# Overlapping the last batch-norm column of layer 0 with the turn back to node-major and the first layer norms

A Trainium2 kernel in raw Bass, reviewed for correctness before it was run.

## The reference

~~~python
import numpy as np
import jax
import jax.numpy as jnp
def _softmax(x, axis=-1):
    return jax.nn.softmax(x, axis=axis)
def _gelu(x):
    return jax.nn.gelu(x, approximate=True)
def _silu(x):
    return jax.nn.silu(x)
def _sigmoid(x):
    return jax.nn.sigmoid(x)
def _layernorm(x, axis=-1, eps=1e-05):
    m = jnp.mean(x, axis=axis, keepdims=True)
    v = jnp.var(x, axis=axis, keepdims=True)
    return (x - m) / jnp.sqrt(v + eps)
def _scatter_add(tgt, idx, src, axis=0):
    return tgt.at[idx].add(src)
def _segment_sum(src, seg, n):
    return jax.ops.segment_sum(src, seg, n)
kernel_name = 'mk_gnn_resnorm_d2_gnn_r8_bdb2ae'
def setup_inputs(seed: int=0):
    np.random.seed(seed)
    _w = jnp.asarray
    def _rec_inputs():
        import jax
        import jax.numpy as jnp
        _gk = jax.random.key(seed)
        x = -0.0002117 + 1 * jax.random.normal(jax.random.fold_in(_gk, 1), (1250, 512), jnp.float32)
        _s = jax.random.randint(jax.random.fold_in(_gk, 2), (10000,), 0, 1250, jnp.int32)
        _d = jax.random.randint(jax.random.fold_in(_gk, 3), (10000,), 0, 1250, jnp.int32)
        _loop = jnp.arange(1250, dtype=jnp.int32)
        src = jnp.concatenate([_s, _d, _loop])
        dst = jnp.concatenate([_d, _s, _loop])
        _o = jnp.argsort(dst, stable=True)
        src = src[_o]
        dst = dst[_o]
        edge_attr_128 = 0.000283511 + 1.00007 * jax.random.normal(jax.random.fold_in(_gk, 11), (21250, 128), jnp.float32)
        edge_attr_64 = -5.3897e-05 + 0.999841 * jax.random.normal(jax.random.fold_in(_gk, 12), (21250, 64), jnp.float32)
        return (x, src, dst, edge_attr_128, edge_attr_64)
    x, src, dst, edge_attr_128, edge_attr_64 = _rec_inputs()
    def _L0_gnn_setup():
        import jax, jax.numpy as jnp
        import numpy as np
        N, E, H, ED = (6250, 50000, 512, 64)
        BN_EPS = 1e-05
        def _bn(h, g, b):
            mu = jnp.mean(h, axis=0)
            var = jnp.mean(jnp.square(h - mu), axis=0)
            return (h - mu) * jax.lax.rsqrt(var + BN_EPS) * g + b
        key = jax.random.key(seed)
        ks = jax.random.split(key, 8)
        s = lambda d: 1.0 / np.sqrt(d)
        return {'x': jax.random.normal(ks[0], (N, H), jnp.float32), 'edge_attr': jax.random.normal(ks[1], (E, ED), jnp.float32), 'edge_index': jax.random.randint(ks[2], (2, E), 0, N, jnp.int32), 'W_e': jax.random.normal(ks[3], (ED, H), jnp.float32) * s(ED), 'b_e': jnp.zeros((H,), jnp.float32), 'W1': jax.random.normal(ks[4], (H, 2 * H), jnp.float32) * s(H), 'b1': jnp.zeros((2 * H,), jnp.float32), 'g1': jnp.ones((2 * H,), jnp.float32), 'beta1': jnp.zeros((2 * H,), jnp.float32), 'W2': jax.random.normal(ks[5], (2 * H, H), jnp.float32) * s(2 * H), 'b2': jnp.zeros((H,), jnp.float32), 'g2': jnp.ones((H,), jnp.float32), 'beta2': jnp.zeros((H,), jnp.float32), 'eps': jnp.zeros((), jnp.float32)}
    _L0_gnn_all = _L0_gnn_setup()
    _L0_gnn_in = {k: v for k, v in _L0_gnn_all.items() if k in ('W_e', 'b_e', 'W1', 'b1', 'g1', 'beta1', 'W2', 'b2', 'g2', 'beta2', 'eps')}
    del _L0_gnn_all
    def _L1_gnn_setup():
        import jax, jax.numpy as jnp
        import numpy as np
        N, E = (1250, 18750)
        HD, ED = (512, 128)
        BN_EPS = 1e-05
        key = jax.random.key(seed)
        ks = jax.random.split(key, 16)
        s = 0.02
        return {'h': jax.random.normal(ks[0], (N, HD), jnp.float32), 'edge_index': jax.random.randint(ks[1], (2, E), 0, N, jnp.int32), 'edge_attr': jax.random.normal(ks[2], (E, ED), jnp.float32), 'W1': jax.random.normal(ks[3], (HD, HD + ED), jnp.float32) * s, 'b1': jnp.zeros((HD,), jnp.float32), 'W2': jax.random.normal(ks[4], (HD, HD), jnp.float32) * s, 'b2': jnp.zeros((HD,), jnp.float32), 'W_ih': jax.random.normal(ks[5], (3 * HD, HD), jnp.float32) * s, 'W_hh': jax.random.normal(ks[6], (3 * HD, HD), jnp.float32) * s, 'b_ih': jnp.zeros((3 * HD,), jnp.float32), 'b_hh': jnp.zeros((3 * HD,), jnp.float32), 'gamma': jnp.ones((HD,), jnp.float32), 'beta': jnp.zeros((HD,), jnp.float32), 'run_mean': jnp.zeros((HD,), jnp.float32), 'run_var': jnp.ones((HD,), jnp.float32)}
    _L1_gnn_all = _L1_gnn_setup()
    _L1_gnn_in = {k: v for k, v in _L1_gnn_all.items() if k in ('W1', 'b1', 'W2', 'b2', 'W_ih', 'W_hh', 'b_ih', 'b_hh', 'gamma', 'beta', 'run_mean', 'run_var')}
    del _L1_gnn_all
    return {'x': x, 'src': src, 'dst': dst, 'edge_attr_128': edge_attr_128, 'edge_attr_64': edge_attr_64, 'L0_gnn_W_e': _L0_gnn_in['W_e'], 'L0_gnn_b_e': _L0_gnn_in['b_e'], 'L0_gnn_W1': _L0_gnn_in['W1'], 'L0_gnn_b1': _L0_gnn_in['b1'], 'L0_gnn_g1': _L0_gnn_in['g1'], 'L0_gnn_beta1': _L0_gnn_in['beta1'], 'L0_gnn_W2': _L0_gnn_in['W2'], 'L0_gnn_b2': _L0_gnn_in['b2'], 'L0_gnn_g2': _L0_gnn_in['g2'], 'L0_gnn_beta2': _L0_gnn_in['beta2'], 'L0_gnn_eps': _L0_gnn_in['eps'], 'L1_gnn_W1': _L1_gnn_in['W1'], 'L1_gnn_b1': _L1_gnn_in['b1'], 'L1_gnn_W2': _L1_gnn_in['W2'], 'L1_gnn_b2': _L1_gnn_in['b2'], 'L1_gnn_W_ih': _L1_gnn_in['W_ih'], 'L1_gnn_W_hh': _L1_gnn_in['W_hh'], 'L1_gnn_b_ih': _L1_gnn_in['b_ih'], 'L1_gnn_b_hh': _L1_gnn_in['b_hh'], 'L1_gnn_gamma': _L1_gnn_in['gamma'], 'L1_gnn_beta': _L1_gnn_in['beta'], 'L1_gnn_run_mean': _L1_gnn_in['run_mean'], 'L1_gnn_run_var': _L1_gnn_in['run_var']}
def reference(x, src, dst, edge_attr_128, edge_attr_64, L0_gnn_W_e, L0_gnn_b_e, L0_gnn_W1, L0_gnn_b1, L0_gnn_g1, L0_gnn_beta1, L0_gnn_W2, L0_gnn_b2, L0_gnn_g2, L0_gnn_beta2, L0_gnn_eps, L1_gnn_W1, L1_gnn_b1, L1_gnn_W2, L1_gnn_b2, L1_gnn_W_ih, L1_gnn_W_hh, L1_gnn_b_ih, L1_gnn_b_hh, L1_gnn_gamma, L1_gnn_beta, L1_gnn_run_mean, L1_gnn_run_var):
    import jax
    import jax.numpy as jnp
    def _L0_gnn_ref(x, edge_attr, edge_index, W_e, b_e, W1, b1, g1, beta1, W2, b2, g2, beta2, eps):
        import jax, jax.numpy as jnp
        import numpy as np
        N, E, H, ED = (6250, 50000, 512, 64)
        BN_EPS = 1e-05
        def _bn(h, g, b):
            mu = jnp.mean(h, axis=0)
            var = jnp.mean(jnp.square(h - mu), axis=0)
            return (h - mu) * jax.lax.rsqrt(var + BN_EPS) * g + b
        src, dst = (edge_index[0], edge_index[1])
        msg = jax.nn.relu(x[src] + edge_attr @ W_e + b_e)
        aggr = jax.ops.segment_sum(msg, dst, num_segments=x.shape[0])
        h = (1.0 + eps) * x + aggr
        h = jax.nn.silu(_bn(h @ W1 + b1, g1, beta1))
        h = h @ W2 + b2
        return jax.nn.silu(_bn(h, g2, beta2))
    def _L1_gnn_ref(h, edge_index, edge_attr, W1, b1, W2, b2, W_ih, W_hh, b_ih, b_hh, gamma, beta, run_mean, run_var):
        import jax, jax.numpy as jnp
        import numpy as np
        N, E = (1250, 18750)
        HD, ED = (512, 128)
        BN_EPS = 1e-05
        src, dst = (edge_index[0], edge_index[1])
        m_in = jnp.concatenate([h[src], edge_attr], axis=1)
        m = jax.nn.relu(m_in @ W1.T + b1) @ W2.T + b2
        agg = jax.ops.segment_sum(m, dst, num_segments=h.shape[0])
        gi = agg @ W_ih.T + b_ih
        gh = h @ W_hh.T + b_hh
        i_r, i_z, i_n = jnp.split(gi, 3, axis=1)
        h_r, h_z, h_n = jnp.split(gh, 3, axis=1)
        r = jax.nn.sigmoid(i_r + h_r)
        z = jax.nn.sigmoid(i_z + h_z)
        n = jnp.tanh(i_n + r * h_n)
        h_new = (1.0 - z) * n + z * h
        bn = gamma * (h_new - run_mean) * jax.lax.rsqrt(run_var + BN_EPS) + beta
        return h + bn
    edge_index = jnp.stack([src, dst])
    x = _layernorm(x + _L0_gnn_ref(x, edge_attr_64, edge_index, L0_gnn_W_e, L0_gnn_b_e, L0_gnn_W1, L0_gnn_b1, L0_gnn_g1, L0_gnn_beta1, L0_gnn_W2, L0_gnn_b2, L0_gnn_g2, L0_gnn_beta2, L0_gnn_eps), axis=-1)
    x = _layernorm(x + _L1_gnn_ref(x, edge_index, edge_attr_128, L1_gnn_W1, L1_gnn_b1, L1_gnn_W2, L1_gnn_b2, L1_gnn_W_ih, L1_gnn_W_hh, L1_gnn_b_ih, L1_gnn_b_hh, L1_gnn_gamma, L1_gnn_beta, L1_gnn_run_mean, L1_gnn_run_var), axis=-1)
    return x
_drawn_inputs = setup_inputs
def setup_inputs(seed=0):
    import zlib
    import numpy as np
    out = dict(_drawn_inputs(seed))
    spreads = {'L0_gnn_b_e': (0.0, 0.1),
     'L0_gnn_b1': (0.0, 0.8),
     'L0_gnn_g1': (1.0, 0.2),
     'L0_gnn_beta1': (0.0, 0.1),
     'L0_gnn_b2': (0.0, 0.8),
     'L0_gnn_g2': (1.0, 0.2),
     'L0_gnn_beta2': (0.0, 0.1),
     'L1_gnn_b1': (0.0, 0.1),
     'L1_gnn_b2': (0.0, 0.1),
     'L1_gnn_b_ih': (0.0, 0.456),
     'L1_gnn_b_hh': (0.0, 0.613),
     'L1_gnn_gamma': (1.0, 0.2),
     'L1_gnn_beta': (0.0, 0.1),
     'L1_gnn_run_mean': (0.0, 0.1),
     'L1_gnn_run_var': (1.0, 0.575)}
    factors = {}
    for name, (base, spread) in spreads.items():
        noise = np.random.default_rng([zlib.crc32(name.encode()), seed]).standard_normal(out[name].shape)
        drawn = base * np.exp(spread * noise) if base else spread * noise
        out[name] = jnp.asarray(drawn.astype(out[name].dtype))
    for name, factor in factors.items():
        out[name] = (out[name] * factor).astype(out[name].dtype)
    return out
~~~

## The kernel before

This version passed the check below.

Parts that the change does not touch are left out, as marked.

~~~python
from contextlib import ExitStack
import concourse.bass as bass
from concourse import mybir
F32 = mybir.dt.float32
F32R = mybir.dt.float32r
I32 = mybir.dt.int32
ALU = mybir.AluOpType
ACT = mybir.ActivationFunctionType
P = 128
N, E, D = 1250, 21250, 512
ED0, ED1 = 64, 128
H0 = 2 * D
EPS = 1e-5
KD = D // P
KH = H0 // P
GROUP = 12
TILES = -(-E // P)
GROUPS = -(-TILES // GROUP)
CHUNK = 4
CHUNKS = -(-TILES // CHUNK)
STEPS = -(-TILES // 2)
BLOCKS = -(-N // P)
RAW, ADD_BANKS, PLACE_BANKS, MSG, HOT, RING = 14, 2, 3, 6, 3, 3
SUM_LAG = 2
TURN_X = 3
BE_HI, BE_LO, WITH_BE = 64, 96, 97
COPY_AFTER, TURN_AFTER, ADD_AFTER = 0, 1, 1
FIN = 4
XB = 2
XQ = BLOCKS // XB
NODE_CHUNKS = [(0, 4 * P), (4 * P, 3 * P), (7 * P, N - 7 * P)]
COLS = {}
for _name, _k in (("b1", KH), ("g1", KH), ("beta1", KH), ("b2", KD), ("g2", KD), ("beta2", KD),
                  ("b_ih", 3 * KD), ("b_hh", 3 * KD), ("gamma", KD), ("beta", KD),
                  ("run_mean", KD), ("run_var", KD), ("eps", 1)):
    COLS[_name] = (sum(w for _, w in COLS.values()), _k)
NCOLS = sum(w for _, w in COLS.values())
KB = 1024
def rows_in(block):
    return min(P, N - block * P)
def blocks_of(q):
    at, w = NODE_CHUNKS[q]
    return range(at // P, -(-(at + w) // P))
def gnn_program(nc, x, src, dst, attr0, attr1, W_e, b_e, W1, W2, V1h, V1e, v_b1, V2, v_b2, Wg, cols, out):
    with ExitStack() as ctx:
        base = -(-nc.sbuf_base // 64) * 64
        A0 = base + 10 * KB + KB // 2
# ... lines 48 to 50 left out
        def sem(name):
            return ctx.enter_context(nc.semaphore(name))
        def psum(name, shape):
            return ctx.enter_context(nc.psum_tensor(name, shape, F32))
        small = [base]
        def keep(name, width, dt=F32, parts=P):
            t = at(name, [parts, width], dt, small[0])
            small[0] += -(-width * 4 // 64) * 64
            assert small[0] <= A0, name
            return t
        src_sb = keep("src_sb", TILES, I32)
        dst_i = keep("dst_i", TILES, I32)
        dst_f = keep("dst_f", TILES)
        in_window = keep("in_window", TILES)
        dst_left = keep("dst_left", TILES)
        iota_f = keep("iota_f", P)
        ident = keep("ident", P)
        ones = keep("ones", P)
        ones_r = keep("ones_r", 2, F32R)
        col = keep("col", NCOLS)
        stats = keep("stats", 2 * 18)
        moments = keep("moments", 2 * 4)
        minus_half = keep("minus_half", KD)
        one_eps = keep("one_eps", 1)
        gate_bias = keep("gate_bias", 2 * KD)
        bn_scale = keep("bn_scale", KD)
        bn_bias = keep("bn_bias", KD)
        base_sb = keep("base_sb", GROUPS)
        base_i = keep("base_i", GROUPS, I32)
        left_n = keep("left_n", 4)
        any_left = keep("any_left", 1, I32)
        lf_idx = keep("lf_idx", 1, I32)
        lf_dst = keep("lf_dst", 1)
        ones_row = keep("ones_row", P, F32R, 1)
        v_b2_hl = keep("v_b2_hl", D, F32R)
        def vec(name, k=0):
            return col[:, COLS[name][0] + k:COLS[name][0] + k + 1]
        W1_hi = at("W1_hi", [P, KD, H0], F32R, A0)
# ... lines 89 to 158 left out
        table_dram = nc.dram_tensor("table_dram", [N, D], F32).ap()
# ... lines 160 to 165 left out
        start_bank = bank[7]
        last_bank = [bank[b] for b in (5, 4, 6, 7, 0, 1, 2, 3, 0, 1)]
        misc = bank[7]
        lf_bank = bank[0]
        src_in, dst_in, we_in, cols_in, w1_in, w2_in = map(
            sem, ("src_in", "dst_in", "we_in", "cols_in", "w1_in", "w2_in"))
        x_in_done = [sem(f"x_in_done{q}") for q in range(XQ)]
        pool_consts, dst_ready, base_ready, base_copied = map(sem, ("pool_consts", "dst_ready", "base_ready", "base_copied"))
        left_ready, left_counted, flag_ready = map(sem, ("left_ready", "left_counted", "flag_ready"))
        eps_ready, x_turned, agg_start, agg_zero = map(sem, ("eps_ready", "x_turned", "agg_start", "agg_zero"))
        we_split, w1_split, w2_split = map(sem, ("we_split", "w1_split", "w2_split"))
        agg_done, agg_high, agg_low = ([sem(f"{n}{L}") for L in range(2)] for n in ("agg_done", "agg_high", "agg_low"))
        mlp_mm, mlp_out, silu_done, s_split = map(sem, ("mlp_mm", "mlp_out", "silu_done", "s_split"))
        var_ready, rstd_ready, bn_ready = map(sem, ("var_ready", "rstd_ready", "bn_ready"))
        rows_in_done, v1h_in, v1e_in, vb2_in, v2_in, wg_in = map(
            sem, ("rows_in_done", "v1h_in", "v1e_in", "vb2_in", "v2_in", "wg_in"))
        v1h_split, v1e_split, vb2_split, v2_split, wg_split = map(
            sem, ("v1h_split", "v1e_split", "vb2_split", "v2_split", "wg_split"))
        wh_in, wh_split = map(sem, ("wh_in", "wh_split"))
        degree_added = sem("degree_added")
        back_turned, back_added, x1_ready, x1_turned, x1_high, x1_low = map(
            sem, ("back_turned", "back_added", "x1_ready", "x1_turned", "x1_high", "x1_low"))
        table_mm, table_ready = map(sem, ("table_mm", "table_ready"))
        table_out = [sem(f"table_out{i}") for i in range(2)]
        m_mm, m_high, m_low = map(sem, ("m_mm", "m_high", "m_low"))
        gate_mm, r_done, z_done, n_in, n_done, gru_done = map(
            sem, ("gate_mm", "r_done", "z_done", "n_in", "n_done", "gru_done"))
        fin_turned, fin_bias, fin_ready = map(sem, ("fin_turned", "fin_bias", "fin_ready"))
        fin_out = [sem(f"fin_out{i}") for i in range(FIN)]
        gate_bias_ready = sem("gate_bias_ready")
        dve_step = sem("dve_step")
        (add_mm, added, relued, low, hot_ready, summed, window_copied, window_turned, window_added,
         attr_high, attr_split) = ([sem(f"{n}{L}") for L in range(2)] for n in (
             "add_mm", "added", "relued", "low", "hot_ready", "summed", "window_copied", "window_turned",
             "window_added", "attr_high", "attr_split"))
        placed, primed = ([sem(f"{n}{L}") for L in range(2)] for n in ("placed", "primed"))
        gathered = [sem(f"gathered{i}") for i in range(RAW)]
        attr_in = [[sem(f"attr_in{L}_{i}") for i in range(RING)] for L in range(2)]
        lf_free, lf_idx_ready, lf_gathered, lf_attr_in, lf_mm, lf_msg_steps, lf_hot_ready, lf_summed, lf_copied, lf_turned, lf_added = (
            [sem(f"{n}{L}") for L in range(2)] for n in (
                "lf_free", "lf_idx_ready", "lf_gathered", "lf_attr_in", "lf_mm", "lf_msg_steps", "lf_hot_ready",
                "lf_summed", "lf_copied", "lf_turned", "lf_added"))
# ... lines 208 to 239 left out
        def _(sp):
# ... lines 241 to 272 left out
            sp.dma_start(W2_raw[:, :, :], W2.rearrange("(k p) n -> p k n", p=P)).then_inc(w2_in, 16)
            sp.wait_ge(mlp_mm, KH * 3)
            sp.dma_start(V1h_raw[:, :, :], V1h.rearrange("(k p) n -> p k n", p=P)).then_inc(v1h_in, 16)
            sp.dma_start(rows[:, :, :], by_block).then_inc(rows_in_done, 16)
            sp.dma_start(V1e_sb[:, :], V1e).then_inc(v1e_in, 16)
            sp.dma_start(vb1_bc[:, :], v_b1.partition_broadcast(P)).then_inc(rows_in_done, 16)
            sp.dma_start(v_b2_raw[:, :], v_b2.partition_broadcast(2)).then_inc(vb2_in, 16)
            for b in range(BLOCKS):
# ... lines 281 to 283 left out
                if b == BLOCKS // 2:
                    sp.wait_ge(back_turned, BLOCKS)
                    sp.wait_ge(v1h_split, 1)
                    for c in range(RING):
# ... lines 288 to 299 left out
            for m in range(KD):
                if m:
                    sp.wait_ge(wg_split, m)
                part = slice(0, (1 if m == 0 else 2) * KD * 3 * P)
                sp.dma_start(Wg_raw[:, part], Wg[m][:, part]).then_inc(wg_in, 16)
            for b in range(BLOCKS):
                sp.wait_ge(fin_ready, b + 1)
# ... lines 307 to 311 left out
        def _(pool):
# ... lines 313 to 334 left out
            def gather_leftover(L):
                pool.wait_ge(flag_ready, 1)
                left = pool.value_load(left_value, min_val=0, max_val=1)
                with pool.If(left > 0):
                    with pool.Fori(0, TILES) as t:
# ... lines 340 to 344 left out
                        pool.indirect_dma_start(rows_of(L, RAW // 2), None, tables[L],
                                                bass.IndirectOffsetOnAxis(ap=lf_idx[:, :], axis=0)
                                                ).then_inc(lf_gathered[L], 16)
            def rstd(n, slot):
                pool.wait_ge(var_ready, n)
                nc.gpsimd.tensor_tensor(moments[:, slot * 4 + 2:slot * 4 + 3], moments[:, slot * 4 + 1:slot * 4 + 2],
                                        minus_half[:, 0:1], ALU.pow).then_inc(rstd_ready, 1)
            nc.gpsimd.iota(iota_i[:, :], [[1, P]], base=0, channel_multiplier=0).then_inc(pool_consts, 1)
            nc.gpsimd.memset(minus_half[:, :], -0.5).then_inc(pool_consts, 1)
            nc.gpsimd.memset(ones[:, :], 1.0).then_inc(pool_consts, 1)
            nc.gpsimd.memset(ident[:, :], 0.0).then_inc(pool_consts, 1)
            nc.gpsimd.memset(v_b2_hl[:, :].bitcast(F32), 0.0).then_inc(pool_consts, 1)
            pool.wait_ge(pool_consts, 5)
            nc.gpsimd.affine_select(out=ident[:, :], in_=ident[:, :], compare_op=ALU.not_equal, fill=1.0, base=0,
                                    pattern=[[-1, P]], channel_multiplier=1).then_inc(pool_consts, 1)
            pool.wait_ge(src_in, 16)
            n = 0
            for L in range(2):
                for t in range(TILES):
                    gather(L, t)
                gather_leftover(L)
                if L == 0:
                    for c in range(KH + KD):
                        n += 1
                        rstd(n, c % 2)
                else:
                    n += 1
                    pool.wait_ge(var_ready, n)
                    nc.gpsimd.tensor_tensor(bn_scale[:, :], bn_scale[:, :], minus_half[:, :],
                                            ALU.pow).then_inc(rstd_ready, 1)
                for b in range(BLOCKS):
                    n += 1
                    rstd(n, b % 2)
                if L == 0:
                    pool.wait_ge(back_turned, BLOCKS)
                    for k in range(KD):
                        nc.gpsimd.memset(agg[1][:, k, :], 0.0).then_inc(agg_zero, 1)
                    nc.gpsimd.memset(deg_r[:, :].bitcast(F32), 0.0).then_inc(agg_zero, 1)
        @block.tensor
        def _(pe):
            def product(acc, terms, start=True, stop=True):
                passes = [(a, b) for a_hi, a_lo, b_hi, b_lo in terms for a, b in ((a_hi, b_hi), (a_hi, b_lo), (a_lo, b_hi))]
                for i, (a, b) in enumerate(passes):
                    mm = nc.tensor.matmul(acc, a, b, start=start and i == 0,
                                          stop=stop and i == len(passes) - 1)
                return mm
            def keep_busy(turns):
                for _ in range(turns):
                    nc.tensor.transpose(bank[3][:, 0:P], ident[:, :], ident[:, :])
            def edge_product(L, t):
                i, c, ks = t // 2, t // CHUNK, slice(t % CHUNK * P, (t % CHUNK + 1) * P)
                if t % CHUNK == 0:
                    pe.wait_ge(attr_split[L], c + 1)
# ... lines 398 to 447 left out
            def turn_window(L, g):
                pe.wait_ge(window_copied[L], g + 1)
                for k in range(KD):
                    tr = nc.tensor.transpose(sum_bank[g % 2][:, k * P:(k + 1) * P], sums[L][:, g % 2, k * P:(k + 1) * P],
                                             ident[:, :])
                tr.then_inc(window_turned[L], 1)
            def turn_x(b):
                pe.wait_ge(x_in_done[b // XB], 16)
# ... lines 456 to 459 left out
                for k in range(KD):
                    tr = nc.tensor.transpose(start_bank[:, k * P:(k + 1) * P], x_in[:, b, k * P:(k + 1) * P], ident[:, :])
                tr.then_inc(x_turned, 1)
            def edges(L):
                prime(L)
# ... lines 465 to 481 left out
            def leftover(L):
                pe.wait_ge(flag_ready, 1)
                left = pe.value_load(left_value, min_val=0, max_val=1)
                with pe.If(left > 0):
                    K, W = attr_parts[L], (We_raw, V1e_sb)[L]
                    with pe.Fori(0, TILES) as t:
# ... lines 488 to 494 left out
                        for b in range(BLOCKS):
# ... lines 496 to 501 left out
                            for k in range(KD):
                                tr = nc.tensor.transpose(sum_bank[1][:, k * P:(k + 1) * P], sums[L][:, 0, k * P:(k + 1) * P],
                                                         ident[:, :])
                            tr.then_inc(lf_turned[L], 1)
                    pe.wait_ge(agg_done[L], 1)
            def first_product(L, q, acc, terms, start):
# ... lines 508 to 522 left out
            for W_hi, W_lo, X_hi, X_lo, K, M in ((W1_hi, W1_lo, h_hi, h_lo, KD, KH), (W2_hi, W2_lo, s_hi, s_lo, KH, KD)):
# ... lines 524 to 528 left out
                if early:
                    pe.wait_ge(w2_split, KH)
                    pe.wait_ge(s_split, KH - 2)
                    for i, (m, q) in enumerate(each[:early]):
                        pe.wait_ge(mlp_out, n + i - 5)
                        product(bank[2 + (n + i) % 6][:, 0:NODE_CHUNKS[q][1]], terms(m, q, range(K - 2)), stop=False)
                    pe.wait_ge(s_split, KH)
                for i, (m, q) in enumerate(each):
                    if K == KD and q == 0:
                        pe.wait_ge(w1_split, m + 1)
                    if n >= 6 and i >= early:
                        pe.wait_ge(mlp_out, n - 5)
                    acc = bank[2 + n % 6][:, 0:NODE_CHUNKS[q][1]]
                    if K == KD and m == 0:
                        first_product(0, q, acc, terms(m, q, range(K)), True).then_inc(mlp_mm, 1)
                    elif i < early:
                        product(acc, terms(m, q, [K - 2, K - 1]), start=False).then_inc(mlp_mm, 1)
                    else:
                        product(acc, terms(m, q, range(K))).then_inc(mlp_mm, 1)
                    n += 1
            pe.wait_ge(mlp_out, 3 * (KH + KD))
            for t in range(BLOCKS + 3):
                if t < BLOCKS:
                    r = rows_in(t)
                    for q in range(3):
                        if t == blocks_of(q).start:
                            pe.wait_ge(silu_done, KH + KD + q)
                    if t >= 2:
                        pe.wait_ge(back_added, t - 1)
                    for k in range(KD):
                        tr = nc.tensor.transpose(bank[t % 2][0:r, k * P:(k + 1) * P], y_t[:, k, t * P:t * P + r], ident[:, :])
                    tr.then_inc(back_turned, 1)
                b = t - 2
                if 0 <= b < BLOCKS:
                    r = rows_in(b)
                    pe.wait_ge(x1_ready, b + 1)
                    if b >= 2:
                        pe.wait_ge(x1_low, b - 1)
                    for k in range(KD):
                        tr = nc.tensor.transpose(bank[2 + b % 2][:, k * P:k * P + r], rows[0:r, b, k * P:(k + 1) * P],
                                                 ident[0:r, 0:r])
                    tr.then_inc(x1_turned, 1)
                b = t - 3
                if b >= 0:
                    r = rows_in(b)
                    pe.wait_ge(x1_low, b + 1)
                    if b == 0:
# ... lines 576 to 593 left out
            w = NODE_CHUNKS[0][1]
            product(bank[1][:, 0:w], gate(0, 0, 1, 2)).then_inc(gate_mm, 1)
            product(bank[0][:, 0:w], gate(0, 0, 1, 0), stop=False)
            product(bank[3][:, 0:w], gate(0, 0, 1, 1), stop=False)
# ... lines 598 to 612 left out
            def turn_back(blocks):
                for b in blocks:
# ... lines 615 to 617 left out
                    for k in range(KD):
                        tr = nc.tensor.transpose(last_bank[b][0:r, k * P:(k + 1) * P], bn_t[:, k, b * P:b * P + r], ident[:, :])
                    tr.then_inc(fin_turned, 1)
            n = 0
            for m in range(KD):
# ... lines 623 to 659 left out
        def _(act):
            def copy(to, of):
                return nc.scalar.activation(to, of, ACT.Copy)
            def copy_window(L, g):
# ... lines 664 to 722 left out
            def high_of_sums(L, hi):
                act.wait_ge(agg_done[L], 1)
                for a, w in NODE_CHUNKS:
                    for k in range(KD):
                        copy(hi[:, k, a:a + w], agg[L][:, k, a:a + w]).then_inc(agg_high[L], 1)
            act.dma_start(dst_i[:, :], dst).then_inc(dst_in, 16)
            for h in range(2):
                act.dma_start(We_raw[h * ED0:(h + 1) * ED0, :], W_e).then_inc(we_in, 16)
            act.dma_start(be_raw[BE_HI:WITH_BE, :], b_e.partition_broadcast(WITH_BE - BE_HI)).then_inc(we_in, 16)
            act.dma_start(col[:, :], cols).then_inc(cols_in, 16)
            edges(0)
            high_of_sums(0, h_hi)
            def silu(c):
                act.wait_ge(bn_ready, c + 1)
                to = pre[:, c % 2, :] if c < KH else y_t[:, c - KH, :]
                at4 = 4 * (c % 2)
                for a, w in NODE_CHUNKS if c == KH + KD - 1 else [(0, N)]:
                    nc.scalar.activation(to[:, a:a + w], pre[:, c % 2, a:a + w], ACT.Silu, scale=moments[:, at4 + 2:at4 + 3],
                                         bias=moments[:, at4 + 3:at4 + 4]).then_inc(silu_done, 1)
            n = 0
            for c in range(KH + KD):
                if c == KH:
                    silu(c - 1)
                for q, (a, w) in enumerate(NODE_CHUNKS):
                    act.wait_ge(mlp_mm, n + 1)
                    if c >= 2 and q == 0:
                        act.wait_ge(s_split, min(c - 1, KH))
                        act.wait_ge(silu_done, c - 1)
                    nc.scalar.activation(pre[:, c % 2, a:a + w], bank[2 + n % 6][:, 0:w], ACT.Identity,
                                         bias=vec("b1", c) if c < KH else vec("b2", c - KH)).then_inc(mlp_out, 1)
                    n += 1
                    if q == 0 and c not in (0, KH):
                        silu(c - 1)
            silu(KH + KD - 1)
            for b in range(BLOCKS):
                r = rows_in(b)
                act.wait_ge(x1_turned, b + 1)
                copy(x1_hi[:, :, b * P:b * P + r], feature_major(bank[2 + b % 2])[:, :, 0:r]).then_inc(x1_high, 1)
            edges(1)
            high_of_sums(1, r_hi)
            n = 0
            for m in range(KD):
                for a, w in NODE_CHUNKS:
                    act.wait_ge(m_mm, n + 1)
                    copy(m_hi[:, m, a:a + w], bank[4 + n % 3][:, 0:w]).then_inc(m_high, 1)
                    n += 1
            act.wait_ge(gate_bias_ready, 1)
            def last_norm(blocks):
                for b in blocks:
# ... lines 772 to 775 left out
                    nc.scalar.activation(fin[0:r, b % FIN, :], last_bank[b][0:r, :], ACT.Identity,
                                         scale=moments[0:r, at4 + 2:at4 + 3],
                                         bias=moments[0:r, at4 + 3:at4 + 4]).then_inc(fin_ready, 1)
            n = 0
            for m in range(KD):
                for a, w in NODE_CHUNKS:
# ... lines 782 to 792 left out
                    nc.scalar.activation(g_n[:, 0:w], g_r[:, n % 2, 0:w], ACT.Tanh,
                                         bias=vec("b_ih", 2 * KD + m)).then_inc(n_done, 1)
                    act.wait_ge(gate_mm, 4 * n + 4)
                    nc.scalar.activation(g_z[:, n % 2, 0:w], four[3][:, 0:w], ACT.Sigmoid,
# ... lines 797 to 800 left out
        def _(dve):
            steps = [0]
            def link(ins):
                steps[0] += 1
                ins.then_inc(dve_step, 1)
                dve.wait_ge(dve_step, steps[0])
            def low_part(to, value, high):
                return nc.vector.tensor_tensor(to, value, high.bitcast(F32), ALU.subtract)
            def split(hi, lo, raw):
# ... lines 810 to 820 left out
            def left_flag():
                dve.wait_ge(left_counted, 1)
                nc.vector.tensor_scalar(any_left[0:1, :], misc[0:1, 16:17], 0.0, None, ALU.is_gt).then_inc(flag_ready, 1)
            dve.wait_ge(dst_in, 16)
            nc.vector.tensor_copy(dst_f[:, :], dst_i[:, :]).then_inc(dst_ready, 1)
# ... lines 826 to 839 left out
            nc.vector.scalar_tensor_tensor(We_hi[be, :], be_hi[be, :].bitcast(F32), ident[be, BE_HI:BE_HI + 1], be_lo[be, :],
                                           ALU.mult, ALU.add).then_inc(we_split, 1)
            dve.wait_ge(cols_in, 16)
            nc.vector.tensor_scalar(one_eps[:, :], vec("eps"), 1.0, None, ALU.add).then_inc(eps_ready, 1)
            dve.wait_ge(base_ready, 1)
            nc.vector.tensor_scalar(base_sb[:, :], misc[:, 0:GROUPS], float(N - P), None, ALU.min).then_inc(base_copied, 1)
            dve.wait_ge(base_copied, 1)
            for g in range(GROUPS):
# ... lines 848 to 866 left out
            def low_message(L, t):
                dve.wait_ge(relued[L], t + 1)
                nc.vector.scalar_tensor_tensor(msg_lo[L][:, t % MSG, :], edge_bank(t) if odd(t) else rows_of(L, t), 0.0,
                                               msg_hi[L][:, t % MSG, :].bitcast(F32), ALU.max,
                                               ALU.subtract).then_inc(low[L], 1)
            def add_product(L, t):
                wait_gathered(dve, L, t)
                dve.wait_ge(add_mm[L], t + 1)
                nc.vector.tensor_tensor(rows_of(L, t), edge_bank(t), rows_of(L, t),
                                        ALU.add).then_inc(added[L], 1)
            def add_window(L, g):
                first_node = dve.value_load(base_i[0:1, g:g + 1], min_val=0, max_val=N - P)
# ... lines 879 to 885 left out
                here = agg[L][:, :, bass.ds(first_node, P)]
                nc.vector.tensor_tensor(here, feature_major(sum_bank[g % 2]), here, ALU.add).then_inc(window_added[L], 1)
                if L == 1:
                    if g:
                        dve.wait_ge(degree_added, g)
                    here = deg_r[0:2, bass.ds(first_node, P)]
                    nc.vector.tensor_tensor(here, degree_bank[0:2, 0:P], here.bitcast(F32), ALU.add).then_inc(degree_added, 1)
            def add_step(L, g):
                step = last_step(g) + SUM_LAG + ADD_AFTER
# ... lines 895 to 936 left out
            def leftover(L):
                dve.wait_ge(flag_ready, 1)
                left = dve.value_load(left_value, min_val=0, max_val=1)
                with dve.If(left > 0):
# ... lines 941 to 944 left out
                    with dve.Fori(0, TILES) as t:
# ... lines 946 to 948 left out
                        nc.vector.tensor_tensor(lf_msg[L][:, :], lf_bank[:, :], rows_of(L, RAW // 2),
                                                ALU.add).then_inc(lf_msg_steps[L], 1)
                        dve.wait_ge(lf_msg_steps[L], t * 3 + 2)
                        nc.vector.tensor_scalar(lf_msg[L][:, :], lf_msg[L][:, :], 0.0, None,
                                                ALU.max).then_inc(lf_msg_steps[L], 1)
                        dve.wait_ge(lf_msg_steps[L], t * 3 + 3)
                        for b in range(BLOCKS):
# ... lines 956 to 959 left out
                            if L == 1:
                                here = deg_r[0:2, b * P:b * P + r]
                                nc.vector.tensor_tensor(here, degree_bank[0:2, 0:r], here.bitcast(F32),
                                                        ALU.add).then_inc(lf_added[1], 1)
                            nc.vector.tensor_copy(sums[L][:, 0, :], sum_bank[0][:, :]).then_inc(lf_copied[L], 1)
                            dve.wait_ge(lf_turned[L], t * BLOCKS + b + 1)
# ... lines 966 to 974 left out
            def low_of_sums(L, hi, lo):
                for q, (a, w) in enumerate(NODE_CHUNKS):
                    for k in range(KD):
                        dve.wait_ge(agg_high[L], q * KD + k + 1)
                        low_part(lo[:, k, a:a + w], agg[L][:, k, a:a + w], hi[:, k, a:a + w]).then_inc(agg_low[L], 1)
            def add_stats(slot, parts, q, value):
                at = slot * 18 + q * 6
                return nc.vector.bn_stats(stats[0:parts, at:at + 6], value)
            def variance(slot, parts, n):
                link(nc.vector.bn_aggr(moments[0:parts, slot * 4:slot * 4 + 2], stats[0:parts, slot * 18:slot * 18 + 6 * n]))
                at4 = slot * 4 + 1
                nc.vector.tensor_scalar(moments[0:parts, at4:at4 + 1], moments[0:parts, at4:at4 + 1], EPS, None,
                                        ALU.add).then_inc(var_ready, 1)
            edges(0)
            low_of_sums(0, h_hi, h_lo)
            rstds = [0]
            def rstd_now():
                rstds[0] += 1
                dve.wait_ge(rstd_ready, rstds[0])
            def node_stats(c, q):
                a, w = NODE_CHUNKS[q]
                dve.wait_ge(mlp_out, 3 * c + q + 1)
                return add_stats(c % 2, P, q, pre[:, c % 2, a:a + w])
            def split_hidden(c):
                dve.wait_ge(silu_done, c + 1)
                split(s_hi[:, c, :], s_lo[:, c, :], pre[:, c % 2, :]).then_inc(s_split, 1)
            for c in range(KH + KD):
                for q in range(3):
                    if q or not 0 < c < KH:
                        i = node_stats(c, q)
                link(i)
                variance(c % 2, P, 3)
                if c + W1_FIRST < KH:
                    split_w1(c + W1_FIRST)
                rstd_now()
                at4 = 4 * (c % 2)
                g, beta = (vec("g1", c), vec("beta1", c)) if c < KH else (vec("g2", c - KH), vec("beta2", c - KH))
                link(nc.vector.tensor_tensor(moments[:, at4 + 2:at4 + 3], moments[:, at4 + 2:at4 + 3], g, ALU.mult))
                link(nc.vector.tensor_tensor(moments[:, at4 + 3:at4 + 4], moments[:, at4:at4 + 1], moments[:, at4 + 2:at4 + 3],
                                             ALU.mult))
                nc.vector.tensor_tensor(moments[:, at4 + 3:at4 + 4], beta, moments[:, at4 + 3:at4 + 4],
                                        ALU.subtract).then_inc(bn_ready, 1)
                if c < KH:
                    if c == 0:
                        dve.wait_ge(w2_in, 16)
                    for k in range(KH):
                        if k * (KH - W1_FIRST) // KH == c:
                            split_w2(k)
                    if c < KH - 1:
                        node_stats(c + 1, 0)
                    split_hidden(c)
                if c == KH:
                    dve.wait_ge(v1h_in, 16)
                    split(V1h_hi[:, :, :], V1h_lo[:, :, :], V1h_raw[:, :, :]).then_inc(v1h_split, 1)
                if c == KH + 1:
                    dve.wait_ge(v1h_split, 1)
                    dve.wait_ge(v1e_in, 16)
                    split(V1e_hi[:, :], V1e_lo[:, :], V1e_sb[:, :]).then_inc(v1e_split, 1)
                    dve.wait_ge(vb2_in, 16)
                    link(split(v_b2_hl[0:2, :], v_b2_raw[:, :], v_b2_raw[:, :]))
                    link(nc.vector.tensor_scalar(v_b2_raw[:, :], v_b2_raw[:, :], ident[0:2, 1:2], None, ALU.mult))
                    nc.vector.scalar_tensor_tensor(v_b2_hl[0:2, :], v_b2_hl[0:2, :].bitcast(F32), ident[0:2, 0:1], v_b2_raw[:, :],
                                                   ALU.mult, ALU.add).then_inc(vb2_split, 1)
            def normalize(to, parts, slot):
                rstd_now()
                return nc.vector.tensor_scalar(to, lnx[0:parts, slot, :], moments[0:parts, slot * 4:slot * 4 + 1],
                                               moments[0:parts, slot * 4 + 2:slot * 4 + 3], ALU.subtract, ALU.mult)
            dve.wait_ge(rows_in_done, 32)
            for t in range(BLOCKS + 3):
                if t < BLOCKS:
                    r = rows_in(t)
                    dve.wait_ge(back_turned, t + 1)
                    if t == 1:
                        dve.wait_ge(silu_done, KH + KD + 2)
                    if t >= 2:
                        dve.wait_ge(x1_ready, t - 1)
                    i = nc.vector.tensor_tensor(lnx[0:r, t % 2, :], bank[t % 2][0:r, :], rows[0:r, t, :], ALU.add)
                    i.then_inc(back_added, 1)
                    dve.wait_ge(back_added, t + 1)
                    link(add_stats(t % 2, r, 0, lnx[0:r, t % 2, :]))
                    variance(t % 2, r, 1)
                b = t - 1
                if 0 <= b < BLOCKS:
                    r = rows_in(b)
                    normalize(rows[0:r, b, :], r, b % 2).then_inc(x1_ready, 1)
                b = t - 2
                if 0 <= b < BLOCKS:
                    r = rows_in(b)
                    dve.wait_ge(x1_high, b + 1)
                    low_part(x1_lo[:, :, b * P:b * P + r], feature_major(bank[2 + b % 2])[:, :, 0:r],
                             x1_hi[:, :, b * P:b * P + r]).then_inc(x1_low, 1)
                b = t - 3
                if b >= 0:
                    r = rows_in(b)
                    dve.wait_ge(table_mm, b + 1)
                    if b >= 2:
                        dve.wait_ge(table_out[b % 2], 16 * (b // 2))
                    nc.vector.tensor_tensor(table_sb[0:r, b % 2, :], bank[4 + b % 2][0:r, :], vb1_bc[0:r, :],
                                            ALU.add).then_inc(table_ready, 1)
            edges(1)
            dve.wait_ge(v2_in, 16 * KD)
# ... lines 1076 to 1078 left out
            def split_gates(m):
                dve.wait_ge(wg_in, 16 * (m + 1))
                parts = 1 if m == 0 else 2
                flat = (t[:, 0:parts, :, :, :].rearrange("p a k g n -> p (a k g n)") for t in (Wg_hi[m % 2], Wg_lo[m % 2]))
                split(*flat, Wg_raw[:, 0:parts * KD * 3 * P]).then_inc(wg_split, 1)
            n = 0
            for m in range(KD):
                for q, (a, w) in enumerate(NODE_CHUNKS):
                    dve.wait_ge(m_high, n + 1)
                    low_part(m_lo[q][:, m, :], bank[4 + n % 3][:, 0:w], m_hi[:, m, a:a + w]).then_inc(m_low, 1)
                    n += 1
                    if n == 6:
                        split_gates(0)
            at_ih, at_hh = COLS["b_ih"][0], COLS["b_hh"][0]
            nc.vector.tensor_tensor(gate_bias[:, :], col[:, at_ih:at_ih + 2 * KD], col[:, at_hh:at_hh + 2 * KD],
                                    ALU.add).then_inc(gate_bias_ready, 1)
            at_var = COLS["run_var"][0]
            nc.vector.tensor_scalar(bn_scale[:, :], col[:, at_var:at_var + KD], EPS, None, ALU.add).then_inc(var_ready, 1)
            rstd_now()
            a = {name: COLS[name][0] for name in ("gamma", "beta", "run_mean")}
# ... lines 1099 to 1101 left out
            def last_blocks(blocks):
                def last_bias(b):
                    r, at4 = rows_in(b), 4 * (b % 2)
                    rstd_now()
                    nc.vector.scalar_tensor_tensor(moments[0:r, at4 + 3:at4 + 4], moments[0:r, at4:at4 + 1], -1.0,
                                                   moments[0:r, at4 + 2:at4 + 3], ALU.mult, ALU.mult).then_inc(fin_bias, 1)
                for b in blocks:
                    r = rows_in(b)
# ... lines 1110 to 1118 left out
            for m in range(KD):
                for q, (a, w) in enumerate(NODE_CHUNKS):
# ... lines 1121 to 1130 left out
                    link(nc.vector.scalar_tensor_tensor(gr, four[1][:, 0:w], vec("b_hh", 2 * KD + m), gr, ALU.add, ALU.mult))
                    nc.vector.tensor_tensor(gr, gr, four[2][:, 0:w], ALU.add).then_inc(n_in, 1)
                    dve.wait_ge(n_done, n + 1)
                    link(nc.vector.tensor_tensor(gd, gh, gn, ALU.subtract))
# ... lines 1135 to 1137 left out
                    nc.vector.scalar_tensor_tensor(bn_t[:, m, a:a + w], gd, bn_scale[:, m:m + 1], gb,
                                                   ALU.mult, ALU.add).then_inc(gru_done, 1)
                    n += 1
                    if q == 0 and m + 1 < KD:
                        split_gates(m + 1)
            last_blocks(blocks_of(2))
def kernel(**inputs):
# ... lines 1145 to 1183 left out
    args = [nc.dram_tensor(k, v.shape, mybir.dt.from_np(v.dtype), kind="ExternalInput").ap() for k, v in arrays.items()]
    args.append(nc.dram_tensor("out", (N, D), F32, kind="ExternalOutput").ap())
# ... lines 1186 to 1189 left out
~~~

## The change

The change shortens the serial tail of layer 0. Statistics of the last feature column (`c == KH + KD - 1`) are taken straight from the matmul's PSUM banks, and `b2` is folded into the batch-norm shift afterwards. For the first `HEAD` node blocks, the three finished feature columns are transposed and added to the residual while the last column is still being normalised. The last Silu is cut into `LAST_PIECES` so that block 0 is released early. Layer-norm moments move to slots 2 and 3, so they no longer collide with batch-norm scale and bias still in use.

~~~diff
--- before.py
+++ after.py
@@ -28,8 +28,11 @@
 FIN = 4
 XB = 2
 XQ = BLOCKS // XB
 NODE_CHUNKS = [(0, 4 * P), (4 * P, 3 * P), (7 * P, N - 7 * P)]
+LAST_PIECES = [(0, P), (P, 3 * P), (4 * P, 3 * P), (7 * P, N - 7 * P)]
+HEAD = 2
+KA = KD - 1
 COLS = {}
 for _name, _k in (("b1", KH), ("g1", KH), ("beta1", KH), ("b2", KD), ("g2", KD), ("beta2", KD),
                   ("b_ih", 3 * KD), ("b_hh", 3 * KD), ("gamma", KD), ("beta", KD),
                   ("run_mean", KD), ("run_var", KD), ("eps", 1)):
@@ -68,9 +71,9 @@
         ones = keep("ones", P)
         ones_r = keep("ones_r", 2, F32R)
         col = keep("col", NCOLS)
         stats = keep("stats", 2 * 18)
-        moments = keep("moments", 2 * 4)
+        moments = keep("moments", 4 * 4)
         minus_half = keep("minus_half", KD)
         one_eps = keep("one_eps", 1)
         gate_bias = keep("gate_bias", 2 * KD)
         bn_scale = keep("bn_scale", KD)
@@ -182,8 +185,9 @@
         v1h_split, v1e_split, vb2_split, v2_split, wg_split = map(
             sem, ("v1h_split", "v1e_split", "vb2_split", "v2_split", "wg_split"))
         wh_in, wh_split = map(sem, ("wh_in", "wh_split"))
         degree_added = sem("degree_added")
+        last_stats, head_turned, head_added = map(sem, ("last_stats", "head_turned", "head_added"))
         back_turned, back_added, x1_ready, x1_turned, x1_high, x1_low = map(
             sem, ("back_turned", "back_added", "x1_ready", "x1_turned", "x1_high", "x1_low"))
         table_mm, table_ready = map(sem, ("table_mm", "table_ready"))
         table_out = [sem(f"table_out{i}") for i in range(2)]
@@ -373,9 +377,9 @@
                     nc.gpsimd.tensor_tensor(bn_scale[:, :], bn_scale[:, :], minus_half[:, :],
                                             ALU.pow).then_inc(rstd_ready, 1)
                 for b in range(BLOCKS):
                     n += 1
-                    rstd(n, b % 2)
+                    rstd(n, (2 if L == 0 else 0) + b % 2)
                 if L == 0:
                     pool.wait_ge(back_turned, BLOCKS)
                     for k in range(KD):
                         nc.gpsimd.memset(agg[1][:, k, :], 0.0).then_inc(agg_zero, 1)
@@ -545,20 +549,30 @@
                         product(acc, terms(m, q, [K - 2, K - 1]), start=False).then_inc(mlp_mm, 1)
                     else:
                         product(acc, terms(m, q, range(K))).then_inc(mlp_mm, 1)
                     n += 1
+            def turn_y(t, ks):
+                r = rows_in(t)
+                for k in ks:
+                    tr = nc.tensor.transpose(bank[t % 2][0:r, k * P:(k + 1) * P], y_t[:, k, t * P:t * P + r], ident[:, :])
+                return tr
+            pe.wait_ge(silu_done, KH + KD - 1)
+            for t in range(HEAD):
+                turn_y(t, range(KA)).then_inc(head_turned, 1)
             pe.wait_ge(mlp_out, 3 * (KH + KD))
+            keep_busy(16)
             for t in range(BLOCKS + 3):
                 if t < BLOCKS:
-                    r = rows_in(t)
-                    for q in range(3):
-                        if t == blocks_of(q).start:
-                            pe.wait_ge(silu_done, KH + KD + q)
-                    if t >= 2:
+                    for i, (at_node, _) in enumerate(LAST_PIECES):
+                        if t == at_node // P:
+                            pe.wait_ge(silu_done, KH + KD + i)
+                    if t < HEAD:
+                        pe.wait_ge(head_added, t + 1)
+                        turn_y(t, [KA]).then_inc(back_turned, 1)
+                        keep_busy(8)
+                    else:
                         pe.wait_ge(back_added, t - 1)
-                    for k in range(KD):
-                        tr = nc.tensor.transpose(bank[t % 2][0:r, k * P:(k + 1) * P], y_t[:, k, t * P:t * P + r], ident[:, :])
-                    tr.then_inc(back_turned, 1)
+                        turn_y(t, range(KD)).then_inc(back_turned, 1)
                 b = t - 2
                 if 0 <= b < BLOCKS:
                     r = rows_in(b)
                     pe.wait_ge(x1_ready, b + 1)
@@ -735,17 +749,19 @@
             def silu(c):
                 act.wait_ge(bn_ready, c + 1)
                 to = pre[:, c % 2, :] if c < KH else y_t[:, c - KH, :]
                 at4 = 4 * (c % 2)
-                for a, w in NODE_CHUNKS if c == KH + KD - 1 else [(0, N)]:
+                for a, w in LAST_PIECES if c == KH + KD - 1 else [(0, N)]:
                     nc.scalar.activation(to[:, a:a + w], pre[:, c % 2, a:a + w], ACT.Silu, scale=moments[:, at4 + 2:at4 + 3],
                                          bias=moments[:, at4 + 3:at4 + 4]).then_inc(silu_done, 1)
             n = 0
             for c in range(KH + KD):
                 if c == KH:
                     silu(c - 1)
                 for q, (a, w) in enumerate(NODE_CHUNKS):
                     act.wait_ge(mlp_mm, n + 1)
+                    if c == KH + KD - 1:
+                        act.wait_ge(last_stats, q + 1)
                     if c >= 2 and q == 0:
                         act.wait_ge(s_split, min(c - 1, KH))
                         act.wait_ge(silu_done, c - 1)
                     nc.scalar.activation(pre[:, c % 2, a:a + w], bank[2 + n % 6][:, 0:w], ACT.Identity,
@@ -992,27 +1008,52 @@
                 rstds[0] += 1
                 dve.wait_ge(rstd_ready, rstds[0])
             def node_stats(c, q):
                 a, w = NODE_CHUNKS[q]
+                if c == KH + KD - 1:
+                    n = 3 * c + q
+                    dve.wait_ge(mlp_mm, n + 1)
+                    i = add_stats(c % 2, P, q, bank[2 + n % 6][:, 0:w])
+                    i.then_inc(last_stats, 1)
+                    return i
                 dve.wait_ge(mlp_out, 3 * c + q + 1)
                 return add_stats(c % 2, P, q, pre[:, c % 2, a:a + w])
             def split_hidden(c):
                 dve.wait_ge(silu_done, c + 1)
                 split(s_hi[:, c, :], s_lo[:, c, :], pre[:, c % 2, :]).then_inc(s_split, 1)
+            def head_add(t, cols):
+                if cols.start == 0:
+                    if t == 0:
+                        dve.wait_ge(rows_in_done, 32)
+                    dve.wait_ge(head_turned, t + 1)
+                else:
+                    dve.wait_ge(back_turned, t + 1)
+                return nc.vector.tensor_tensor(lnx[:, t, cols], bank[t][:, cols], rows[:, t, cols], ALU.add)
+            def head_stats(t, part, cols):
+                return add_stats(t, P, part, lnx[:, t, cols])
             for c in range(KH + KD):
                 for q in range(3):
                     if q or not 0 < c < KH:
                         i = node_stats(c, q)
-                link(i)
+                if c == KH + KD - 1:
+                    dve.wait_ge(last_stats, 3)
+                else:
+                    link(i)
                 variance(c % 2, P, 3)
+                if c == KH + KD - 1:
+                    head_add(0, slice(0, KA * P)).then_inc(head_added, 1)
                 if c + W1_FIRST < KH:
                     split_w1(c + W1_FIRST)
                 rstd_now()
                 at4 = 4 * (c % 2)
                 g, beta = (vec("g1", c), vec("beta1", c)) if c < KH else (vec("g2", c - KH), vec("beta2", c - KH))
                 link(nc.vector.tensor_tensor(moments[:, at4 + 2:at4 + 3], moments[:, at4 + 2:at4 + 3], g, ALU.mult))
-                link(nc.vector.tensor_tensor(moments[:, at4 + 3:at4 + 4], moments[:, at4:at4 + 1], moments[:, at4 + 2:at4 + 3],
-                                             ALU.mult))
+                if c == KH + KD - 1:
+                    link(nc.vector.scalar_tensor_tensor(moments[:, at4 + 3:at4 + 4], moments[:, at4:at4 + 1], vec("b2", c - KH),
+                                                        moments[:, at4 + 2:at4 + 3], ALU.add, ALU.mult))
+                else:
+                    link(nc.vector.tensor_tensor(moments[:, at4 + 3:at4 + 4], moments[:, at4:at4 + 1],
+                                                 moments[:, at4 + 2:at4 + 3], ALU.mult))
                 nc.vector.tensor_tensor(moments[:, at4 + 3:at4 + 4], beta, moments[:, at4 + 3:at4 + 4],
                                         ALU.subtract).then_inc(bn_ready, 1)
                 if c < KH:
                     if c == 0:
@@ -1034,30 +1075,46 @@
                     link(split(v_b2_hl[0:2, :], v_b2_raw[:, :], v_b2_raw[:, :]))
                     link(nc.vector.tensor_scalar(v_b2_raw[:, :], v_b2_raw[:, :], ident[0:2, 1:2], None, ALU.mult))
                     nc.vector.scalar_tensor_tensor(v_b2_hl[0:2, :], v_b2_hl[0:2, :].bitcast(F32), ident[0:2, 0:1], v_b2_raw[:, :],
                                                    ALU.mult, ALU.add).then_inc(vb2_split, 1)
-            def normalize(to, parts, slot):
+            def ln_variance(t, n):
+                r, at, at4 = rows_in(t), t % 2 * 18, 8 + 4 * (t % 2)
+                link(nc.vector.bn_aggr(moments[0:r, at4:at4 + 2], stats[0:r, at:at + 6 * n]))
+                nc.vector.tensor_scalar(moments[0:r, at4 + 1:at4 + 2], moments[0:r, at4 + 1:at4 + 2], EPS, None,
+                                        ALU.add).then_inc(var_ready, 1)
+            def normalize(b):
+                r, at4 = rows_in(b), 8 + 4 * (b % 2)
                 rstd_now()
-                return nc.vector.tensor_scalar(to, lnx[0:parts, slot, :], moments[0:parts, slot * 4:slot * 4 + 1],
-                                               moments[0:parts, slot * 4 + 2:slot * 4 + 3], ALU.subtract, ALU.mult)
-            dve.wait_ge(rows_in_done, 32)
+                nc.vector.tensor_scalar(rows[0:r, b, :], lnx[0:r, b % 2, :], moments[0:r, at4:at4 + 1],
+                                        moments[0:r, at4 + 2:at4 + 3], ALU.subtract, ALU.mult).then_inc(x1_ready, 1)
+            early, late = slice(0, KA * P), slice(KA * P, D)
             for t in range(BLOCKS + 3):
-                if t < BLOCKS:
+                if t < HEAD:
+                    if t == 0:
+                        dve.wait_ge(head_added, 1)
+                        head_stats(0, 0, early)
+                    else:
+                        normalize(0)
+                    head_add(t, late).then_inc(back_added, 1)
+                    dve.wait_ge(back_added, t + 1)
+                    link(head_stats(t, 1, late))
+                    ln_variance(t, 2)
+                    if t == 0:
+                        head_add(1, early).then_inc(head_added, 1)
+                        dve.wait_ge(head_added, 2)
+                        link(head_stats(1, 0, early))
+                elif t < BLOCKS:
                     r = rows_in(t)
                     dve.wait_ge(back_turned, t + 1)
-                    if t == 1:
-                        dve.wait_ge(silu_done, KH + KD + 2)
-                    if t >= 2:
-                        dve.wait_ge(x1_ready, t - 1)
+                    dve.wait_ge(x1_ready, t - 1)
                     i = nc.vector.tensor_tensor(lnx[0:r, t % 2, :], bank[t % 2][0:r, :], rows[0:r, t, :], ALU.add)
                     i.then_inc(back_added, 1)
                     dve.wait_ge(back_added, t + 1)
                     link(add_stats(t % 2, r, 0, lnx[0:r, t % 2, :]))
-                    variance(t % 2, r, 1)
+                    ln_variance(t, 1)
                 b = t - 1
-                if 0 <= b < BLOCKS:
-                    r = rows_in(b)
-                    normalize(rows[0:r, b, :], r, b % 2).then_inc(x1_ready, 1)
+                if 1 <= b < BLOCKS:
+                    normalize(b)
                 b = t - 2
                 if 0 <= b < BLOCKS:
                     r = rows_in(b)
                     dve.wait_ge(x1_high, b + 1)
~~~

## The check

The check is the build for the chip, then a run in the instruction-level simulator with its race detector on. The run must end, and the outputs must be finite and agree with the reference within bounds. The ways it can end:

A. it passes
B. a data race: two accesses to the same memory (SBUF, PSUM or DRAM) that nothing orders, a PSUM bank conflict among them
C. a semaphore race: a wait that different increments can meet, or an increment or clear that is not ordered with a wait and can change what the wait sees
D. deadlock or hang: instructions wait on each other for ever, whether the build finds the cycle, the simulator stops, or the run times out
E. NaN or inf turns up in an output or on the way
F. wrong values: finite, but they differ from the reference by more than the check allows
G. a read of memory that was never written or still holds another tile's data, or an access out of bounds
H. the build refuses the kernel: no space, an operand or instruction that the hardware rules do not allow, or a check of the builder such as low-precision accumulation
I. the chip stops the program with an error

## The review, before the run

**Counts.** `silu_done` gets 11 increments for c = 0..10, then four for `LAST_PIECES`. PE waits for 12, 13, 14 and 15 at t = 0, 1, 4 and 7, and blocks 2 and 3 lie in the piece waited for at t = 1. `back_turned` still totals 10. `head_turned`, `head_added` and `last_stats` reach 2, 2 and 3, matching their waits. `var_ready` and `rstd_ready` keep 12 + 10 in order, because `normalize(0)` moves to t = 1 and the generic branch skips b = 0.

**Deadlock.** DVE takes `last_stats` 1 after `mlp_mm` 34. ACT then evicts q = 0 and runs `silu(10)`. PE passes `silu_done` 11 and issues the head transposes, and DVE's `head_add(0)` proceeds. `head_added` 2 needs only `back_turned` 1. No cycle is visible.

**PSUM.** c = 11 uses banks 5, 6 and 7, and `act.wait_ge(last_stats, q + 1)` keeps ACT out of a bank until DVE has finished reading it. Head blocks use banks 0 and 1. The late transpose into the same bank waits on `head_added`. `keep_busy` writes bank 3 after `mlp_out` 36 and before the x1 turns. These are safe.

**Moments and stats.** `moments` at 16 floats still fills one 64-byte unit. Pool slot `2 + b % 2` matches `8 + 4 * (t % 2)`. Pool's write of `moments[6]` for c = 11 must follow `silu(9)`'s read. DVE's earlier waits on `mlp_out` 32 and 33 cover that, because those evictions follow `silu(9)` on ACT. Stats slots are rewritten only after a linked `bn_aggr`.

**Numerics.** The variance ignores the bias. The shift is `beta - (mean + b2) * scale`, applied to `pre`, which includes `b2`. Pieces of 384 and 128 through `bn_aggr` are fine, since 512/384/354 already worked.

**DVE self-dependencies.** `head_stats` follows a wait on `head_added` or `back_added`. Rewriting `lnx` at t >= 2 waits on `x1_ready`. These are closed.

**Least trusted: `pre[:, 1, :]` on ACT for c = 11.** ACT writes it in three Identity evictions (`mlp_out` 34, 35, 36) and then reads it in `silu(11)`, whose only wait is `act.wait_ge(bn_ready, c + 1)`.

Before the change, DVE's `node_stats` waited on `mlp_out` 36, so `bn_ready` 12 proved all three writes had landed. Now `node_stats` waits on `mlp_mm`, and its early return skips the `mlp_out` wait.

Tracing `bn_ready` 12 backwards:
- `last_stats` 3 leads to `mlp_mm` 36, and PE's last product waited only for `mlp_out` 30.
- `rstd_ready` 12 leads to `var_ready` 12, which is DVE again.
- `head_add(0)` leads to `head_turned` 1 and then `silu_done` 11, which is `silu(10)`. ACT issues that after the q = 0 eviction but before q = 1 and q = 2.

So columns 0..511 are ordered, but 512..895 and 896..1249 are not. The reads by the pieces at 512 and 896 have only ACT program order behind them. PE's `mlp_out` 36 wait comes after the `head_turned` increments and does not feed `bn_ready`.

Elsewhere the kernel treats program order as insufficient. DVE uses `link`, waits on its own `degree_added` many instructions later, and waits on its own `x1_ready`. ACT itself waits on `silu_done`, `c - 1`, before rewriting `pre`. The Trainium skill's VectorE page measures same-engine read-after-write without a semaphore as stale, and includes a ScalarE accumulator case. A detector based on semaphore order should report this pair. Values would probably be right in simulated time.

**Not visible.** Where `lnx` and `x1_hi` sit relative to `pre` is left out. The removed `silu_done` 14 wait seems explained by moments slot 1. An overlap with `pre` would be another race.

Chances: A 0.27, B 0.62, C 0.02, D 0.03, E 0.01, F 0.02, G 0.01, H 0.02, I 0.00.

Forecast: B.

## The result

The version failed with a data race.

~~~text
RaceCondition: Single-core race (core 0)
READ(pre_120) without proper synchronization with prior op WRITE(pre_120) which is Activation instruction #421, but this READ is only synchronized with Activation instructions through #420.
Prior Instruction I-8483 : ACT Activation wait:S[last_stats]>=2 out=[dt.float32@pre_120_set+1762:[[2500, 128], [1, 384]]] in=[dt.float32@banks_set+3072:[[4096, 128], [1, 384]], dt.float32@col_58_set+27:[[77, 128], [1, 1]], 1, 0] func=ActivationFunctionType.Identity  update:S[mlp_out]++1
Current Instruction I-8490 : ACT Activation out=[dt.float32@y_t_121_set+4262:[[5000, 128], [1, 384]]] in=[dt.float32@pre_120_set+1762:[[2500, 128], [1, 384]], dt.float32@moments_60_set+7:[[16, 128], [1, 1]], dt.float32@moments_60_set+6:[[16, 128], [1, 1]], 0] func=ActivationFunctionType.Silu  update:S[silu_done]++1
~~~

## The repair

A later version passed the same check. Against the failing version:

~~~diff
--- before.py
+++ after.py
@@ -742,18 +742,20 @@
             act.dma_start(dst_i[:, :], dst).then_inc(dst_in, 16)
             for h in range(2):
                 act.dma_start(We_raw[h * ED0:(h + 1) * ED0, :], W_e).then_inc(we_in, 16)
             act.dma_start(be_raw[BE_HI:WITH_BE, :], b_e.partition_broadcast(WITH_BE - BE_HI)).then_inc(we_in, 16)
             act.dma_start(col[:, :], cols).then_inc(cols_in, 16)
             edges(0)
             high_of_sums(0, h_hi)
             def silu(c):
                 act.wait_ge(bn_ready, c + 1)
+                if c == KH + KD - 1:
+                    act.wait_ge(mlp_out, 3 * (KH + KD))
                 to = pre[:, c % 2, :] if c < KH else y_t[:, c - KH, :]
                 at4 = 4 * (c % 2)
                 for a, w in LAST_PIECES if c == KH + KD - 1 else [(0, N)]:
                     nc.scalar.activation(to[:, a:a + w], pre[:, c % 2, a:a + w], ACT.Silu, scale=moments[:, at4 + 2:at4 + 3],
                                          bias=moments[:, at4 + 3:at4 + 4]).then_inc(silu_done, 1)
             n = 0
             for c in range(KH + KD):
                 if c == KH:
                     silu(c - 1)
~~~

## Why

**The fault.** For the last feature column, c = `KH + KD - 1` = 11, ACT writes `pre[:, 1, :]` in three Identity evictions. These bring `mlp_out` to 34, 35 and 36. ACT then reads the same slot in `silu(11)`, whose only wait was `act.wait_ge(bn_ready, c + 1)`. That wait must therefore carry the news that the evictions have finished.

Before the change it did. `node_stats` waited on `dve.wait_ge(mlp_out, 3 * c + q + 1)`, which for c = 11 reaches 36, and only afterwards could DVE raise `bn_ready` to 12. The change gave c = 11 its own branch. That branch reads the PSUM bank, waits with `dve.wait_ge(mlp_mm, n + 1)` and returns before the `mlp_out` line. The statistics no longer depend on `pre`, so the order that came along with them is lost. The new `act.wait_ge(last_stats, q + 1)` orders DVE's bank read before ACT's eviction. It says nothing about when the eviction's write lands.

**Reading the message.** The tensor `pre` has rows of 2500 elements, two slots of 1250. Offset 1762 is 1250 + 512 with width 384: slot 1, node chunk q = 1. The writer's `wait:S[last_stats]>=2` confirms q = 1 of c = 11. The reader writes `y_t` at 4262 = 3 · 1250 + 512, the third entry of `LAST_PIECES`, `(4 * P, 3 * P)`. So the pair is eviction q = 1 and the Silu piece over the same 384 columns.

The checker knew ACT only "through #420", and the eviction is #421. The code accounts for that frontier:

- At c = 11 ACT issues eviction q = 0, then `silu(10)`, then eviction q = 1.
- `silu(10)` brings `silu_done` to 11, and PE waits for that in `pe.wait_ge(silu_done, KH + KD - 1)`.
- PE then raises `head_turned` to 1, and `head_add(0, ...)` on DVE waits for it before the final `bn_ready` increment.

So `bn_ready` 12 brings back knowledge of ACT up to `silu(10)`, one instruction short of eviction q = 1. That #420 is `silu(10)` is read from this order; the message does not name it. The first two pieces, columns 0 to 511, fall inside that frontier and were not reported. The fourth piece, from 896, reads what eviction q = 2 wrote and was just as unordered, but the run stopped at the third.

**The repair.** It adds, for c = 11 only, `act.wait_ge(mlp_out, 3 * (KH + KD))`, which is 36. In the code shown only the evictions raise `mlp_out`, and 36 is its final value, so the wait holds until all three writes into the slot have completed. It covers the third and the fourth piece alike. It cannot block for ever, since the three evictions precede `silu(KH + KD - 1)` in ACT's code and do not depend on it. This is a true cure: the reader waits on the writer's own completion semaphore. For c below 11, `node_stats` still waits on `mlp_out`, so no other call needed the line.

Everything else in the change stays as it was and passes: the head transposes, `keep_busy`, the wider `moments`, the folding of `b2`, and the removal of DVE's `silu_done` wait. `LAST_PIECES` plays no part in the race: from column 512 on it has the same pieces as `NODE_CHUNKS`.

**Not settled.** The values of the failing version were never compared with the reference, so whether it computed wrong numbers is unknown.

## On a chip

Harm on a chip is possible in principle but looks unlikely here: nothing but ACT's program order protects the read, and the Trainium skill's page "VectorE: DVE Perf Modes" measures same-engine read-after-write without a semaphore as stale, a ScalarE accumulator output used as the next `scale` among the cases. That page also reports that one intervening DVE op removes the staleness, and here further ACT instructions and, in practice, the wait for the statistics chain lie between each unordered write and its read. No measurement shown covers this ScalarE pattern, so the size of the risk is an inference from the code.

## The review in hindsight

The review named the pair and the letter. The deciding step was to ask what `bn_ready` 12 still proves once `node_stats` returns early, and to trace each of its sources backwards: `mlp_mm` 36, `rstd_ready` 12 and `head_turned` 1. The last gave the exact frontier: "ACT issues that after the q = 0 eviction but before q = 1 and q = 2." From it followed that columns 0 to 511 were ordered and 512 onwards were not, which matches the reported offset 1762 and "through #420".

It also used the kernel's own habits, `link` and the waits on its own semaphores, as evidence that program order would not be accepted.

The doubt left open over a possible overlap of `lnx` or `x1_hi` with `pre` did not turn into a reported race: the later version passed with those lines untouched.

## What to carry to other kernels

When a consumer is moved to an earlier source, such as statistics read from PSUM instead of from the evicted copy, list every later reader that relied on the old wait. A wait that seems to serve one engine may be the only thing that proves another engine's own writes have finished. Trace the remaining semaphore back to the last instruction of the writing engine that it still covers, and compare that with the writes being read. For this read after a write on ACT, program order did not count as ordering for the checker; a wait on the writer's own completion semaphore, to a count reached only when all three writes had completed, did.
